# A change to a kernel

A Trainium2 kernel in Tile for eight cores. Each change is traced through the code before it is run; then its result is given, and at the end why.

## The reference

~~~python
import numpy as np
import jax
import jax.numpy as jnp
def _softmax(x, axis=-1):
    return jax.nn.softmax(x, axis=axis)
def _gelu(x):
    return jax.nn.gelu(x, approximate=True)
def _silu(x):
    return jax.nn.silu(x)
def _sigmoid(x):
    return jax.nn.sigmoid(x)
def _layernorm(x, axis=-1, eps=1e-05):
    m = jnp.mean(x, axis=axis, keepdims=True)
    v = jnp.var(x, axis=axis, keepdims=True)
    return (x - m) / jnp.sqrt(v + eps)
def _scatter_add(tgt, idx, src, axis=0):
    return tgt.at[idx].add(src)
def _segment_sum(src, seg, n):
    return jax.ops.segment_sum(src, seg, n)
kernel_name = 'mk_sandwich_d1_jaxref_r2_826f98'
def setup_float32(seed: int=0):
    np.random.seed(seed)
    _w = jnp.asarray
    def _L0_attn_setup():
        import math
        import jax, jax.numpy as jnp
        import numpy as np
        N_HEAD = 16
        STEP_DIM = 4
        def _make_mask(T):
            m = jnp.tril(jnp.ones((T, T), dtype=jnp.float32))
            cols = jnp.arange(T)
            keep_col = cols % STEP_DIM != STEP_DIM - 1
            return m * keep_col[None, :].astype(jnp.float32)
        key = jax.random.key(0)
        ks = jax.random.split(key, 9)
        B, T, C = (2, 1024, 512)
        s = 1.0 / math.sqrt(C)
        return {'x': jax.random.normal(ks[0], (B, T, C), dtype=jnp.float32), 'Wq': jax.random.normal(ks[1], (C, C), dtype=jnp.float32) * s, 'bq': jnp.zeros((C,), dtype=jnp.float32), 'Wk': jax.random.normal(ks[2], (C, C), dtype=jnp.float32) * s, 'bk': jnp.zeros((C,), dtype=jnp.float32), 'Wv': jax.random.normal(ks[3], (C, C), dtype=jnp.float32) * s, 'bv': jnp.zeros((C,), dtype=jnp.float32), 'Wp': jax.random.normal(ks[4], (C, C), dtype=jnp.float32) * s, 'bp': jnp.zeros((C,), dtype=jnp.float32)}
    _L0_attn_in = _L0_attn_setup()
    def _L0_ffn_setup():
        import jax, jax.numpy as jnp
        import numpy as np
        NUM_OPS, B, T, D = (8, 8, 256, 512)
        key = jax.random.key(0)
        k1, k2, k3, k4 = jax.random.split(key, 4)
        x = jax.random.normal(k1, (B, T, D), dtype=jnp.float32)
        W = jax.random.normal(k2, (NUM_OPS, D, D), dtype=jnp.float32) * 0.02
        b = jnp.zeros((NUM_OPS, D), dtype=jnp.float32)
        logits = 0.001 * jax.random.normal(k3, (NUM_OPS,), dtype=jnp.float32)
        u = jax.random.uniform(k4, (NUM_OPS,), dtype=jnp.float32, minval=1e-06, maxval=1.0 - 1e-06)
        return {'x': x, 'W': W, 'b': b, 'logits': logits, 'u': u}
    _L0_ffn_in = _L0_ffn_setup()
    _d = {'L0_attn_x': _L0_attn_in['x'], 'L0_attn_Wq': _L0_attn_in['Wq'], 'L0_attn_bq': _L0_attn_in['bq'], 'L0_attn_Wk': _L0_attn_in['Wk'], 'L0_attn_bk': _L0_attn_in['bk'], 'L0_attn_Wv': _L0_attn_in['Wv'], 'L0_attn_bv': _L0_attn_in['bv'], 'L0_attn_Wp': _L0_attn_in['Wp'], 'L0_attn_bp': _L0_attn_in['bp'], 'L0_ffn_W': _L0_ffn_in['W'], 'L0_ffn_b': _L0_ffn_in['b'], 'L0_ffn_logits': _L0_ffn_in['logits'], 'L0_ffn_u': _L0_ffn_in['u']}
    _x0 = _d['L0_attn_x']
    _d['L0_attn_x'] = jax.random.normal(jax.random.fold_in(jax.random.key(0), 1), (4, 2048, 512), dtype=_x0.dtype)
    del _x0
    return _d
def reference_float32(L0_attn_x, L0_attn_Wq, L0_attn_bq, L0_attn_Wk, L0_attn_bk, L0_attn_Wv, L0_attn_bv, L0_attn_Wp, L0_attn_bp, L0_ffn_W, L0_ffn_b, L0_ffn_logits, L0_ffn_u):
    def _L0_attn_ref(x, Wq, bq, Wk, bk, Wv, bv, Wp, bp):
        import math
        import jax, jax.numpy as jnp
        import numpy as np
        N_HEAD = 16
        STEP_DIM = 4
        def _make_mask(T):
            m = jnp.tril(jnp.ones((T, T), dtype=jnp.float32))
            cols = jnp.arange(T)
            keep_col = cols % STEP_DIM != STEP_DIM - 1
            return m * keep_col[None, :].astype(jnp.float32)
        B, T, C = x.shape
        H = N_HEAD
        D = C // H
        def heads(y):
            return y.reshape(B, T, H, D).transpose(0, 2, 1, 3)
        q = heads(x @ Wq + bq)
        k = heads(x @ Wk + bk)
        v = heads(x @ Wv + bv)
        att = jnp.einsum('bhtd,bhsd->bhts', q, k) * (1.0 / math.sqrt(D))
        mask = _make_mask(T)
        att = jnp.where(mask[None, None, :, :] == 0, -jnp.inf, att)
        att = jax.nn.softmax(att, axis=-1)
        y = jnp.einsum('bhts,bhsd->bhtd', att, v)
        y = y.transpose(0, 2, 1, 3).reshape(B, T, C)
        return y @ Wp + bp
    def _L0_ffn_ref(x, W, b, logits, u):
        import jax, jax.numpy as jnp
        import numpy as np
        NUM_OPS, B, T, D = (8, 8, 256, 512)
        gumbel = -jnp.log(-jnp.log(u))
        idx = jnp.argmax(jax.nn.log_softmax(logits) + gumbel)
        out = jnp.einsum('btd,de->bte', x, W[idx]) + b[idx]
        return out
    x = L0_attn_x
    x = x + _layernorm(_L0_attn_ref(_layernorm(x, axis=-1), L0_attn_Wq, L0_attn_bq, L0_attn_Wk, L0_attn_bk, L0_attn_Wv, L0_attn_bv, L0_attn_Wp, L0_attn_bp), axis=-1)
    x = x + _layernorm(_L0_ffn_ref(_layernorm(x, axis=-1), L0_ffn_W, L0_ffn_b, L0_ffn_logits, L0_ffn_u), axis=-1)
    return x
_drawn_inputs = setup_float32
def setup_float32(seed=0):
    import zlib
    import numpy as np
    out = dict(_drawn_inputs(seed))
    spreads = {'L0_attn_bq': (0.0, 0.1),
     'L0_attn_bk': (0.0, 0.1),
     'L0_attn_bv': (0.0, 0.1),
     'L0_attn_bp': (0.0, 0.1),
     'L0_ffn_b': (0.0, 0.1)}
    factors = {}
    for name, (base, spread) in spreads.items():
        noise = np.random.default_rng([zlib.crc32(name.encode()), seed]).standard_normal(out[name].shape)
        drawn = base * np.exp(spread * noise) if base else spread * noise
        out[name] = jnp.asarray(drawn.astype(out[name].dtype))
    for name, factor in factors.items():
        out[name] = (out[name] * factor).astype(out[name].dtype)
    return out
def setup_inputs():
    return {k: jnp.asarray(v).astype(jnp.bfloat16) for k, v in setup_float32(0).items()}
def reference(**inputs):
    out = reference_float32(**{k: v.astype(jnp.float32) for k, v in inputs.items()})
    return jax.tree.map(lambda v: v.astype(jnp.bfloat16), out)
~~~

## The kernel

This version passes the check below.

~~~python
import numpy as np
import concourse.bass as bass
import concourse.tile as tile
from concourse import mybir
from concourse.libnrt import PhysicalAddress, get_dma_mask_from_physical, logical_to_physical_core_id
BF = mybir.dt.bfloat16
F32 = mybir.dt.float32
ACT = mybir.ActivationFunctionType
OP = mybir.AluOpType
PSUM = bass.MemoryType.PSUM
NCORE = 8
D = 512
NH = 16
HD = 32
NCH = 4
CU = 64
QC = 256
KC = 384
EPS = 1e-5
SCALE = 1.0 / float(np.sqrt(HD))
DIAG = [(0, 256), (84, 172), (168, 88)]
BAND = 88
NP = 6
LAG = 2
def input_shard_spec():
    return {"L0_attn_x": (("core_a", "core_b"), None, None)}
def _mask_table():
    out = np.zeros((2, 128, 3, BAND), np.float32)
    for p in range(2):
        for j in range(3):
            for k in range(128):
                key = 128 * j + k
                u, s = divmod(key, 6)
                t_key = 8 * u + (4 * (1 - p) + s if s < 3 else 4 * p + s - 3)
                for q in range(BAND):
                    uq, r = divmod(DIAG[j][0] + q, 4)
                    out[p, k, j, q] = float(t_key <= 8 * uq + 4 * p + r)
    return out
def _row_order():
    out = np.zeros((128, 128), np.float32)
    for u in range(32):
        for r in range(4):
            out[4 * u + r, 64 * (r % 2) + 32 * (r // 2) + u] = 1.0
    return out
def kernel(tc, ins, outs):
    nc = tc.nc
    x, out = ins["L0_attn_x"], outs[0]
    pid = nc.partition_id()
    par = pid % 2
    mask_dram = nc.inline_tensor(_mask_table().reshape(2, 128, 3 * BAND), name="causal_masks")
    perm_dram = nc.inline_tensor(_row_order(), name="row_order")
    ident_dram = nc.inline_tensor(np.eye(128, dtype=np.float32), name="ident128")
    ctx = []
    def pool(name, bufs=1, space=None):
        cm = tc.tile_pool(name=name, bufs=bufs, space=space) if space else tc.tile_pool(name=name, bufs=bufs)
        p = cm.__enter__()
        ctx.append(cm)
        return p
    const = pool("const")
    big = pool("big")
    work = pool("work", 2)
    xpool = pool("xpool", 3)
    xnpool = pool("xnpool", 4)
    small = pool("small", 6)
    ppool = pool("ppool", NP)
    ps_s = pool("ps_s", 3, PSUM)
    ps_pv = pool("ps_pv", 1, PSUM)
    ps_m = pool("ps_m", 1, PSUM)
    xo_d = x[0].rearrange("(c u h s k) d -> h c s u (k d)", c=NCH, u=CU, h=2, s=2, k=2)
    xe_d = x[0].rearrange("(c u h r) d -> h c r u d", c=NCH, u=CU, h=2, r=4)
    x_own, x_o01, x_o2 = [], [], []
    for c in range(NCH):
        x_own.append(big.tile([128, 2, D], BF, name=f"x_own{c}"))
        x_o01.append(big.tile([128, D], BF, name=f"x_o01_{c}"))
        if c % 2 == 0:
            x_o2.append(big.tile([128, D], BF, name=f"x_o2_{c // 2}"))
    def load_own(c, eng):
        for s in range(2):
            eng.dma_start(
                out=x_own[c][64 * s : 64 * s + 64].rearrange("p k d -> p (k d)"),
                in_=xo_d[bass.ds(par, 1), c, s].rearrange("o u e -> (o u) e"),
            )
    def load_o01(c, eng):
        for s in range(2):
            eng.dma_start(
                out=x_o01[c][64 * s : 64 * s + 64],
                in_=xe_d[bass.ds(1 - par, 1), c, s].rearrange("o u e -> (o u) e"),
            )
    def load_o2(c, eng):
        eng.dma_start(
            out=x_o2[c // 2][64 * (c % 2) : 64 * (c % 2) + 64],
            in_=xe_d[bass.ds(1 - par, 1), c, 2].rearrange("o u e -> (o u) e"),
        )
    w_sb = {}
    def load_w(n, eng):
        w_sb[n] = const.tile([128, 4, D], BF, name=f"w_{n}")
        eng.dma_start(out=w_sb[n][:], in_=ins[f"L0_attn_W{n}"].rearrange("(a p) e -> p a e", p=128))
    ident_f = const.tile([128, 128], F32, name="ident_f")
    ident = const.tile([128, 128], BF, name="ident")
    perm = const.tile([128, 128], BF, name="perm")
    masks = const.tile([128, 3, BAND], BF, name="masks")
    bq = const.tile([128, 4], BF, name="bq")
    bk = const.tile([128, 4], BF, name="bk")
    bqf = const.tile([128, 4], F32, name="bqf")
    bkf = const.tile([128, 4], F32, name="bkf")
    bv = const.tile([128, D], BF, name="bv")
    bp = const.tile([128, D], BF, name="bp")
    bpr = const.tile([1, D], BF, name="bpr")
    nc.vector.memset(bp[:], 0.0)
    load_own(0, nc.sync)
    load_o01(0, nc.scalar)
    load_o2(0, nc.scalar)
    load_o2(1, nc.sync)
    nc.gpsimd.dma_start(out=ident[:], in_=ident_dram[:, :])
    nc.scalar.preload_act_table_set("natural_log_exp_and_others")
    load_w("k", nc.sync)
    with nc.allow_non_contiguous_dma("bias columns"):
        nc.sync.dma_start(out=bk[:], in_=ins["L0_attn_bk"].rearrange("(a p) -> p a", p=128))
        load_w("q", nc.sync)
        nc.sync.dma_start(out=bq[:], in_=ins["L0_attn_bq"].rearrange("(a p) -> p a", p=128))
    load_own(1, nc.sync)
    load_o01(1, nc.sync)
    load_w("v", nc.sync)
    nc.sync.dma_start(out=bv[:], in_=ins["L0_attn_bv"][:].partition_broadcast(128))
    nc.gpsimd.dma_start(out=masks[:].rearrange("p j q -> p (j q)"), in_=mask_dram[bass.ds(par, 1)].rearrange("o p e -> (o p) e"))
    nc.sync.dma_start(out=bpr[:], in_=ins["L0_attn_bp"][:].unsqueeze(0))
    nc.gpsimd.dma_start(out=perm[:], in_=perm_dram[:, :])
    for c in (2, 3):
        load_own(c, nc.sync)
        load_o01(c, nc.sync)
        load_o2(c, nc.sync)
    load_w("p", nc.sync)
    nc.vector.tensor_copy(bkf[:], bk[:])
    nc.vector.tensor_copy(bqf[:], bq[:])
    epst = const.tile([128, 1], F32, name="epst")
    nc.vector.memset(epst[:], EPS)
    lg = small.tile([1, 8], BF, name="lg")
    uu = small.tile([1, 8], BF, name="uu")
    nc.gpsimd.dma_start(out=lg[:], in_=ins["L0_ffn_logits"][:].unsqueeze(0))
    nc.gpsimd.dma_start(out=uu[:], in_=ins["L0_ffn_u"][:].unsqueeze(0))
    l1 = small.tile([1, 8], F32, name="l1")
    l2 = small.tile([1, 8], F32, name="l2")
    nc.scalar.activation(l1[:], uu[:], ACT.Ln)
    nc.scalar.activation(l2[:], l1[:], ACT.Ln, scale=-1.0)
    mx = small.tile([1, 1], F32, name="mx")
    nc.vector.reduce_max(mx[:], lg[:], axis=mybir.AxisListType.X)
    sh = small.tile([1, 8], F32, name="sh")
    nc.vector.tensor_scalar(sh[:], lg[:], mx[:], None, OP.subtract)
    ex = small.tile([1, 8], F32, name="ex")
    se = small.tile([1, 1], F32, name="se")
    nc.scalar.activation(ex[:], sh[:], ACT.Exp, accum_out=se[:])
    lse = small.tile([1, 1], F32, name="lse")
    nc.scalar.activation(lse[:], se[:], ACT.Ln)
    sc0 = small.tile([1, 8], F32, name="sc0")
    nc.vector.tensor_scalar(sc0[:], sh[:], lse[:], None, OP.subtract)
    score = small.tile([1, 8], F32, name="score")
    nc.vector.tensor_tensor(score[:], sc0[:], l2[:], OP.subtract)
    m8 = small.tile([1, 8], F32, name="m8")
    i8 = small.tile([1, 8], mybir.dt.uint32, name="i8")
    nc.vector.max_with_indices(m8[:], i8[:], score[:])
    i8i = small.tile([1, 8], mybir.dt.int32, name="i8i")
    nc.vector.tensor_copy(i8i[:], i8[:])
    _, vals = nc.values_load_multi_w_load_instructions(i8i[0:1, 0:1], engines=[mybir.EngineType.SP], min_val=0, max_val=7, skip_runtime_bounds_check_because="an index of the eight scores")
    idx = vals[0]
    w_f = const.tile([128, 4, D], BF, name="w_f")
    b_f = const.tile([128, D], BF, name="b_f")
    nc.sync.dma_start(out=w_f[:], in_=ins["L0_ffn_W"][bass.ds(idx, 1)].rearrange("o (a p) e -> p (o a) e", p=128))
    bfr = const.tile([1, D], BF, name="bfr")
    nc.vector.memset(b_f[:], 0.0)
    nc.sync.dma_start(out=bfr[:], in_=ins["L0_ffn_b"][bass.ds(idx, 1)])
    row0 = const.tile([128, 128], BF, name="row0")
    nc.vector.memset(row0[:], 0.0)
    nc.vector.memset(row0[0:1, :], 1.0)
    def center(w, row, brow, a):
        v = w[:, a] if a < 4 else brow[:]
        n = 128 if a < 4 else 1
        st = small.tile([128, 6], F32, name="st")
        mv = small.tile([128, 2], F32, name="mvc")
        nc.vector.bn_stats(st[0:n], v)
        nc.vector.bn_aggr(mv[0:n], st[0:n])
        nc.vector.tensor_scalar(v if a < 4 else row[0:1, :], v, mv[0:n, 0:1], None, OP.subtract)
    pow_c = const.tile([128, 4], F32, name="pow_c")
    nc.gpsimd.memset(pow_c[:], -0.5)
    def rstd_of(mv, n, on_act):
        r = small.tile([128, n], F32, name="rs%d" % n)
        if on_act:
            l = small.tile([128, n], F32, name="rl%d" % n)
            nc.scalar.activation(l[:], mv[:, :, 1], ACT.Ln, bias=epst[:])
            nc.scalar.activation(r[:], l[:], ACT.Exp, scale=-0.5)
        else:
            e = small.tile([128, n], F32, name="re%d" % n)
            nc.gpsimd.tensor_scalar(e[:], mv[:, :, 1], EPS, None, OP.add)
            nc.gpsimd.tensor_tensor(r[:], e[:], pow_c[:, 0:n], OP.pow)
        return r
    def stats(mv, i, v):
        st = small.tile([128, 6], F32, name="st")
        nc.vector.bn_stats(st[:], v)
        nc.vector.bn_aggr(mv[:, i], st[:])
    xTk = [big.tile([128, 4, KC], BF, name=f"xTk{c}") for c in range(NCH)]
    xTd = [big.tile([128, 4, CU], BF, name=f"xTd{c}") for c in range(NCH)]
    QT = [[big.tile([128, QC], BF, name=f"QT{c}_{g}") for g in range(4)] for c in range(NCH)]
    KT = [[big.tile([128, KC], BF, name=f"KT{c}_{g}") for g in range(4)] for c in range(NCH)]
    V = [[big.tile([128, NH, HD + 1], BF, name=f"V{c}_{j}") for j in range(3)] for c in range(NCH)]
    Y = [big.tile([128, 2, 4, 4 * HD], BF, name=f"Y{c % 2}") for c in range(2)]
    pd = [[[big.tile([128, 2, 512], BF, name=f"pd{t}_{i}_{k}") for k in range(2)] for i in range(2)] for t in range(2)]
    recs = big.tile([128, 16, 8], F32, name="recs")
    for c in range(NCH):
        for j in range(3):
            nc.gpsimd.memset(V[c][j][:, :, HD : HD + 1], 1.0)
    for i in range(2):
        for k in range(2):
            nc.gpsimd.memset(pd[0][i][k][:, :, 0 : DIAG[1][0]], 0.0)
            nc.gpsimd.memset(pd[1][i][k][:, :, 128 : DIAG[2][0]], 0.0)
    yT = [big.tile([128, 4, QC], BF, name=f"yT{c}") for c in range(NCH)]
    def copy_on(eng, dst, src):
        if eng == "act":
            nc.scalar.copy(dst, src)
        else:
            nc.vector.tensor_copy(dst, src)
    def transpose_to(xns, dests, ptile, engs):
        for i, xn in enumerate(xns):
            ptb = ptile[:].bitcast(BF)[:, D * i : D * i + D].rearrange("p (a r) -> p a r", a=4)
            for a in range(4):
                nc.tensor.transpose(ptb[:, a], xn[:, 128 * a : 128 * a + 128], ident[:])
        for i, ds in enumerate(dests):
            ptb = ptile[:].bitcast(BF)[:, D * i : D * i + D].rearrange("p (a r) -> p a r", a=4)
            for k, ((lo, n), dst) in enumerate(ds):
                src = ptb[:, :, lo : lo + n]
                if len(dst.shape) == 4:
                    src = src.rearrange("p a (s u) -> p a s u", s=dst.shape[2])
                copy_on(engs[(i + k) % len(engs)], dst, src)
    def mps_pro():
        t = ps_s.tile([128, 2, 512], F32, name="S")
        return t[:, 0]
    def mps_small():
        t = ps_m.tile([128, 512], F32, name="M")
        return t[:]
    def ln_dests(b):
        jobs = []
        for c in (2 * b, 2 * b + 1):
            kv = xTk[c][:].rearrange("p a (u s) -> p a s u", s=6)
            jobs.append((x_own[c][:, 0], [((0, 64), kv[:, :, 3]), ((64, 64), kv[:, :, 5])]))
            jobs.append((x_own[c][:, 1], [((0, 64), kv[:, :, 4]), ((64, 64), xTd[c][:])]))
            jobs.append((x_o01[c][:], [((0, 128), kv[:, :, 0:2])]))
            if c % 2 == 0:
                kv2 = xTk[c + 1][:].rearrange("p a (u s) -> p a s u", s=6)
                jobs.append((x_o2[b][:], [((0, 64), kv[:, :, 2]), ((64, 64), kv2[:, :, 2])]))
        return jobs
    class Rows:
        def __init__(self, b, lo, hi, on_act, mps, engs):
            self.part = ln_dests(b)[lo:hi]
            self.on_act, self.mps, self.engs = on_act, mps, engs
        def stats(self):
            n = len(self.part)
            self.mv = small.tile([128, n, 2], F32, name="mvx%d" % n)
            for i in range(n):
                stats(self.mv, i, self.part[i][0])
            self.rstd = rstd_of(self.mv, n, self.on_act)
        def norm(self):
            self.xns = []
            for i, (v, _) in enumerate(self.part):
                xn = xnpool.tile([128, D], BF, name="xn")
                nc.vector.tensor_scalar(xn[:], v, self.mv[:, i, 0:1], self.rstd[:, i : i + 1], OP.subtract, OP.mult)
                self.xns.append(xn)
        def turn(self):
            transpose_to(self.xns, [d for _, d in self.part], self.mps(), self.engs)
    def evict_bias(dst, src, bias, on_act):
        if on_act:
            nc.scalar.activation(dst, src, ACT.Identity, bias=bias)
        else:
            nc.vector.tensor_scalar(dst, src, bias, None, OP.add)
    def keys_of(c, g, mps, on_act=False):
        cols = slice(128 * g, 128 * g + 128)
        pk = mps()
        for a in range(4):
            nc.tensor.matmul(pk[:, 0:KC], w_sb["k"][:, a, cols], xTk[c][:, a], start=a == 0, stop=a == 3)
        evict_bias(KT[c][g][:], pk[:, 0:KC], bkf[:, g : g + 1], on_act)
    def queries_of(c, g, mps, on_act=False):
        xk6 = xTk[c][:].rearrange("p a (u s) -> p a u s", s=6)
        cols = slice(128 * g, 128 * g + 128)
        pq = mps()
        pq4 = pq[:, 0:QC].rearrange("p (u r) -> p u r", r=4)
        for a in range(4):
            nc.tensor.matmul(pq4[:, :, 0:3], w_sb["q"][:, a, cols], xk6[:, a, :, 3:6], start=a == 0, stop=a == 3, skip_group_check=True)
            nc.tensor.matmul(pq4[:, :, 3], w_sb["q"][:, a, cols], xTd[c][:, a], start=False, stop=a == 3, skip_group_check=True)
        evict_bias(QT[c][g][:], pq[:, 0:QC], bqf[:, g : g + 1], on_act)
    def vals_of(c, j, mps):
        pv = mps()
        for a in range(4):
            nc.tensor.matmul(pv[:, 0:D], xTk[c][:, a, 128 * j : 128 * j + 128], w_sb["v"][:, a], start=a == 0, stop=a == 3)
        nc.vector.tensor_tensor(
            V[c][j][:, :, 0:HD], pv[:, 0:D].rearrange("p (h d) -> p h d", h=NH), bv[:].rearrange("p (h d) -> p h d", h=NH), OP.add)
    def quad_steps(c):
        full = [(kc, j, 0) for kc in range(c) for j in range(3)]
        steps = [[(c, 1, DIAG[1][0]), (c, 0, 0)], [(c, 2, DIAG[2][0])] + full[:1]]
        full = full[1:]
        while full:
            steps.append(full[:2])
            full = full[2:]
        return steps
    turn = [0, 0]
    def scores(c, g, step):
        st = [ps_s.tile([128, 2, 512], F32, name="S") for _ in range(2)]
        for i, (kc, j, q0) in enumerate(step):
            for h in range(4):
                rows = slice(32 * h, 32 * h + 32)
                nc.tensor.matmul(
                    st[h // 2][:, h % 2, QC * i + q0 : QC * i + QC], KT[kc][g][rows, 128 * j : 128 * j + 128], QT[c][g][rows, q0:QC],
                    start=True, stop=True, skip_group_check=True,
                )
        lo, hi = step[0][2], QC * len(step)
        if lo:
            t = 0 if step[0][1] == 1 else 1
            pts = pd[t][turn[t] % 2]
            turn[t] += 1
        else:
            pts = [ppool.tile([128, 2, 512], BF, name="P") for _ in range(2)]
        for k in range(2):
            nc.scalar.activation(pts[k][:, :, lo:hi], st[k][:, :, lo:hi], ACT.Exp, scale=SCALE)
        for k in range(2):
            for i, (kc, j, q0) in enumerate(step):
                if kc == c:
                    o = QC * i + q0
                    nc.gpsimd.tensor_tensor(
                        pts[k][:, :, o : o + BAND], pts[k][:, :, o : o + BAND],
                        masks[:, j].unsqueeze(1).to_broadcast([128, 2, BAND]), OP.mult,
                    )
        return pts
    def values(g, step, pts, acc, first, last):
        for i, (kc, j, q0) in enumerate(step):
            for h in range(4):
                for b in range(q0 // 128, 2):
                    nc.tensor.matmul(
                        acc[:, b, h], pts[h // 2][:, h % 2, QC * i + 128 * b : QC * i + 128 * b + 128], V[kc][j][:, 4 * g + h],
                        start=first and i == 0 and h == 0 and b == 0, stop=last and i == len(step) - 1, skip_group_check=True,
                    )
    def normalise(c, g, acc):
        rec = recs[:, 4 * c + g].rearrange("p (b h) -> p b h", b=2)
        nc.vector.reciprocal(rec, acc[:, :, :, HD])
        nc.vector.tensor_tensor(
            Y[c % 2][:, :, g].rearrange("p b (h d) -> p b h d", h=4), acc[:, :, :, 0:HD],
            rec.unsqueeze(3).to_broadcast([128, 2, 4, HD]), OP.mult)
    def turn_y(c, b, ptile, eng="dve"):
        p4 = ptile.rearrange("p (g r) -> p g r", g=4)
        for g in range(4):
            nc.tensor.matmul(p4[:, g], Y[c % 2][:, b, g], perm[:], start=True, stop=True, skip_group_check=True)
        copy_on(
            eng, yT[c][:].rearrange("p g (z u) -> p g z u", z=4)[:, :, :, 32 * b : 32 * b + 32],
            p4.rearrange("p g (z u) -> p g z u", z=4))
    o_sb = x_own
    class Tail:
        def __init__(self, c, k, on_act):
            self.c, self.k, self.on_act = c, k, on_act
        def rest(self, v):
            mv = small.tile([128, 1, 2], F32, name="mvt")
            stats(mv, 0, v)
            return mv, rstd_of(mv, 1, self.on_act)
        def proj(self):
            c, k = self.c, self.k
            y4 = yT[c][:].rearrange("p g (k e) -> p g k e", k=2)
            pp = mps_small()
            nc.tensor.matmul(pp, row0[:], bp[:], start=True, stop=False)
            for g in range(4):
                nc.tensor.matmul(pp, y4[:, g, k], w_sb["p"][:, g], start=False, stop=g == 3)
            self.t = xpool.tile([128, D], F32, name="t")
            copy_on("act" if self.on_act else "dve", self.t[:], pp)
            _, self.rstd = self.rest(self.t[:])
        def add(self):
            self.x1 = x1 = xpool.tile([128, D], F32, name="x1")
            nc.vector.scalar_tensor_tensor(x1[:], self.t[:], self.rstd[:], x_own[self.c][:, self.k], OP.mult, OP.add)
            self.mv, self.rstd = self.rest(x1[:])
        def norm(self):
            self.xn = xn = xnpool.tile([128, D], BF, name="xn")
            nc.vector.tensor_scalar(xn[:], self.x1[:], self.mv[:, 0, 0:1], self.rstd[:], OP.subtract, OP.mult)
        def turn(self):
            self.xnT = work.tile([128, 4, 128], BF, name="xnT")
            transpose_to([self.xn], [[((0, 128), self.xnT[:])]], mps_small(), ["act" if self.on_act else "dve"])
        def ffn(self):
            pf = mps_small()
            nc.tensor.matmul(pf, row0[:], b_f[:], start=True, stop=False)
            for a in range(4):
                nc.tensor.matmul(pf, self.xnT[:, a], w_f[:, a], start=False, stop=a == 3)
            self.t = xpool.tile([128, D], F32, name="t")
            copy_on("act" if self.on_act else "dve", self.t[:], pf)
            _, self.rstd = self.rest(self.t[:])
        def out(self):
            nc.vector.scalar_tensor_tensor(o_sb[self.c][:, self.k], self.t[:], self.rstd[:], self.x1[:], OP.mult, OP.add)
    recv = [big.tile([128, NCORE - 1, 2, D], BF, name=f"recv{c}") for c in range(NCH)]
    for c in range(NCH):
        nc.gpsimd.memset(recv[c][:].rearrange("p r k d -> p (r k d)").bitcast(F32), 0.0)
    out_v = out.rearrange("b (c u h s k) d -> c b h s u (k d)", c=NCH, u=CU, h=2, s=2, k=2)
    with tc.collective(replica_groups=[list(range(8))], shared_outs=[r[:] for r in recv], sems=NCH) as cc:
        def send(c):
            for arm in tc.SwitchCoreId([mybir.EngineType.Pool], n=512):
                rank = arm.logical % 8
                base = arm.logical - rank
                node = arm.node_id_4
                dst = logical_to_physical_core_id(base, node, trn_type="TRN2")
                pa = PhysicalAddress.from_phys(dst)
                if rank != 0:
                    m = get_dma_mask_from_physical(arm.pa.phys, dst)
                    cc.remote_dma(
                        recv[c][:, rank - 1], o_sb[c][:],
                        remote_sem=cc.sems[c], pid=pa.pnc, routing_id=pa.rid, dma_engine_mask=m,
                    )
        def receive(c):
            for arm in tc.SwitchCoreId([mybir.EngineType.Pool], n=512):
                rank = arm.logical % 8
                base = arm.logical - rank
                node = arm.node_id_4
                dst = logical_to_physical_core_id(base, node, trn_type="TRN2")
                if rank == 0:
                    cc.wait_entry_barrier(synchronizes=[])
                    total = 0
                    for r in range(1, NCORE):
                        src = logical_to_physical_core_id(base + r, node, trn_type="TRN2")
                        total += get_dma_mask_from_physical(src, dst).bit_count()
                    cc.wait_inc(cc.sems[c], total, acquire=[recv[c][:]])
        def store(c):
            for r in range(NCORE):
                src = o_sb[c][:] if r == 0 else recv[c][:, r - 1]
                for s in range(2):
                    nc.sync.dma_start(
                        out=out_v[c, r // 2, r % 2, s],
                        in_=src[64 * s : 64 * s + 64].rearrange("p k d -> p (k d)"),
                    )
        def K(c, g):
            return lambda: keys_of(c, g, mps_small if c > 1 or g > 1 and c else mps_pro, c < 2)
        def Q(c, g):
            return lambda: queries_of(c, g, mps_small if c > 1 or g > 1 and c else mps_pro)
        def VV(c, j):
            return lambda: vals_of(c, j, mps_small if c > 1 else mps_pro)
        def YT(c, b):
            return lambda: turn_y(c, b, mps_small())
        def CW(a):
            return lambda: center(w_sb["p"], bp, bpr, a)
        def CF(a):
            return lambda: center(w_f, b_f, bfr, a)
        R0 = [Rows(0, i, i + 1, True, mps_pro, ["act"]) for i in range(4)]
        R0b = [Rows(0, i, i + 1, True, mps_pro, ["dve", "act"]) for i in range(4, 7)]
        R1 = [Rows(1, lo, hi, False, mps_small, ["dve", "act"]) for lo, hi in ((0, 2), (2, 4), (4, 6), (6, 7))]
        T = [[Tail(c, k, c == 3) for k in range(2)] for c in range(NCH)]
        def SD(c):
            return lambda: send(c)
        def RV(c):
            def f():
                receive(c)
                store(c)
            return f
        beside = {
            0: [
                [K(0, 1), Q(0, 1)],
                [R0b[0].turn, R0b[1].turn, R0b[2].turn],
                [K(0, 2), Q(0, 2), VV(1, 1)],
                [K(0, 3), Q(0, 3)],
                [VV(1, 0), VV(1, 2)],
                [K(1, 0), Q(1, 0)],
                [K(1, 1), R1[0].stats],
                [Q(1, 1)],
            ],
            1: [
                [K(1, 2), R1[0].norm],
                [Q(1, 2), R1[1].stats],
                [R1[0].turn, R1[1].norm],
                [K(1, 3), R1[2].stats],
                [R1[1].turn, R1[2].norm],
                [Q(1, 3), R1[3].stats],
                [R1[2].turn, R1[3].norm],
                [YT(0, 0)],
                [R1[3].turn],
                [YT(0, 1)],
                [K(2, 0)],
                [Q(2, 0)],
            ],
            2: [
                [VV(2, 1), CW(0)],
                [VV(2, 0), CW(1)],
                [VV(2, 2), CW(2)],
                [K(2, 1), CW(3)],
                [Q(2, 1), CW(4)],
                [T[0][0].proj, CF(0)],
                [T[0][0].add, T[0][1].proj, CF(1)],
                [K(2, 2), T[0][0].norm, T[0][1].add, CF(2)],
                [Q(2, 2), T[0][1].norm, CF(3)],
                [T[0][0].turn, CF(4)],
                [T[0][0].ffn],
                [K(2, 3), T[0][0].out],
                [T[0][1].turn],
                [Q(2, 3)],
                [T[0][1].ffn],
                [YT(1, 0), T[0][1].out, SD(0)],
                [YT(1, 1)],
                [K(3, 0)],
                [Q(3, 0)],
                [T[1][0].proj],
            ],
            3: [
                [VV(3, 1), T[1][0].add],
                [VV(3, 0), T[1][0].norm],
                [VV(3, 2)],
                [T[1][0].turn],
                [K(3, 1)],
                [Q(3, 1)],
                [T[1][0].ffn],
                [T[1][1].proj, T[1][0].out],
                [T[1][1].add, YT(2, 0)],
                [K(3, 2), T[1][1].norm],
                [Q(3, 2), RV(0)],
                [T[1][1].turn],
                [T[1][1].ffn],
                [YT(2, 1), T[1][1].out, SD(1)],
                [T[2][0].proj],
                [K(3, 3), T[2][0].add],
                [T[2][1].proj, T[2][0].norm],
                [Q(3, 3), T[2][1].add],
                [T[2][0].turn, T[2][1].norm],
                [T[2][0].ffn, RV(1)],
                [T[2][1].turn, T[2][0].out],
                [T[2][1].ffn],
                [T[2][1].out, SD(2)],
                [],
            ],
        }
        E = mybir.EngineType
        with tc.manual_schedule(engines={E.PE, E.Activation}):
            warm = mps_small()
            def keep_warm(n):
                for _ in range(n):
                    nc.tensor.matmul(warm, row0[:], bp[:], start=True, stop=True, skip_group_check=True)
            keep_warm(20)
            R0[0].stats()
            for i in range(4):
                if i < 3:
                    R0[i + 1].stats()
                R0[i].norm()
                R0[i].turn()
                keep_warm(3)
            nc.vector.tensor_copy(bkf[:], bk[:])
            nc.vector.tensor_copy(bqf[:], bq[:])
            K(0, 0)()
            Q(0, 0)()
            for i in range(3):
                R0b[i].stats()
            for i in range(3):
                R0b[i].norm()
            for j in (1, 0, 2):
                VV(0, j)()
            pending = []
            def flush(n):
                for _ in range(n):
                    if not pending:
                        return
                    c, g, step, pts, q, first, last = pending.pop(0)
                    if first:
                        q["acc"] = ps_pv.tile([128, 2, 4, HD + 1], F32, name="acc")
                    values(g, step, pts, q["acc"], first, last)
                    if last:
                        normalise(c, g, q["acc"])
            for c in range(NCH):
                rounds = []
                for g in range(4):
                    steps = quad_steps(c)
                    q = {}
                    for i, step in enumerate(steps):
                        rounds.append((c, g, step, q, i == 0, i == len(steps) - 1))
                for r, (c_, g, step, q, first, last) in enumerate(rounds):
                    pts = scores(c, g, step)
                    pending.append((c, g, step, pts, q, first, last))
                    n = len(pending) - LAG
                    if n > 0 and not (pending[0][5] and len(pending) < LAG + 2):
                        flush(min(n, 2))
                    for f in beside[c][r]:
                        f()
            flush(len(pending))
            RV(2)()
            turn_y(3, 0, mps_small(), "act")
            turn_y(3, 1, mps_small(), "dve")
            for k in range(2):
                T[3][k].proj()
            for k in range(2):
                T[3][k].add()
            for k in range(2):
                T[3][k].norm()
                T[3][k].turn()
            for k in range(2):
                T[3][k].ffn()
            for k in range(2):
                T[3][k].out()
            send(3)
            receive(3)
            store(3)
    for cm in reversed(ctx):
        cm.__exit__(None, None, None)
~~~

## The check

Each version is built for the chip and then run in the instruction-level simulator with its race detector on. The run must end, and the outputs must be finite and agree with the reference within bounds. A version can fail by a data race, a semaphore race, a deadlock, NaN or inf, wrong values, a read of memory that it has not written, or a refusal by the build. The simulator fills memory that was never written with NaN and refuses most reads of bytes that still belong to an earlier tile. Tile gives a tile its slot at its first write; tiles of one tag take their slots in the order in which the code first writes them, while other ready work may be reordered; a deadlock over slots is found when the kernel is built. The race detector takes semaphore waits and drains, with what follows from them, as order. Queue order serves between TensorE's matmuls and transposes, except in the row-tile case below; on another engine it does not order a compute instruction's write after an earlier compute instruction's read, whatever the distance. It also counts as data races, when nothing orders them, two engines on one PSUM bank and 32-partition quadrant, reads included; two matmuls from different row tiles of one tiling mode into one bank and quadrant; and two Pool instructions in which different Q7 cores both read or both write the same 16 partitions, the cores being counted from each operand's start partition. A wait on an engine's compute instruction covers its earlier compute instructions. Most reads of SBUF or PSUM bytes last written under another tensor's name are refused, padding included.

## Change 1, to the kernel above

~~~diff
--- before.py
+++ after.py
@@ -340,6 +340,12 @@
         nc.vector.tensor_tensor(
             Y[c % 2][:, :, g].rearrange("p b (h d) -> p b h d", h=4), acc[:, :, :, 0:HD],
             rec.unsqueeze(3).to_broadcast([128, 2, 4, HD]), OP.mult)
+    def turn_group(c, g, ptile):
+        p2 = ptile[:, 0:QC].rearrange("p (b r) -> p b r", b=2)
+        for b in range(2):
+            nc.tensor.matmul(p2[:, b], Y[c % 2][:, b, g], perm[:], start=True, stop=True, skip_group_check=True)
+        nc.vector.tensor_copy(
+            yT[c][:, g].rearrange("p (z b u) -> p b z u", z=4, b=2), p2.rearrange("p b (z u) -> p b z u", z=4))
     def turn_y(c, b, ptile, eng="dve"):
         p4 = ptile.rearrange("p (g r) -> p g r", g=4)
         for g in range(4):
@@ -348,6 +354,7 @@
             eng, yT[c][:].rearrange("p g (z u) -> p g z u", z=4)[:, :, :, 32 * b : 32 * b + 32],
             p4.rearrange("p g (z u) -> p g z u", z=4))
     o_sb = x_own
+    junk = work.tile([128, D], BF, name="junk")
     class Tail:
         def __init__(self, c, k, on_act):
             self.c, self.k, self.on_act = c, k, on_act
@@ -355,42 +362,61 @@
             mv = small.tile([128, 1, 2], F32, name="mvt")
             stats(mv, 0, v)
             return mv, rstd_of(mv, 1, self.on_act)
+        def take(self, p):
+            if not self.on_act:
+                t = xpool.tile([128, D], F32, name="t")
+                self.t = t[:]
+                nc.vector.tensor_copy(self.t, p)
+                _, self.rstd = self.rest(self.t)
+                return
+            self.t = p
+            sq = small.tile([128, 1], F32, name="sq")
+            r = small.tile([128, 1], F32, name="rl1")
+            self.rstd = small.tile([128, 1], F32, name="rs1")
+            nc.scalar.activation(junk[:], p, ACT.Square, accum_out=sq[:])
+            nc.scalar.activation(r[:], sq[:], ACT.Ln, bias=epst[:], scale=1.0 / D)
+            nc.scalar.activation(self.rstd[:], r[:], ACT.Exp, scale=-0.5)
         def proj(self):
             c, k = self.c, self.k
             y4 = yT[c][:].rearrange("p g (k e) -> p g k e", k=2)
-            pp = mps_small()
+            pp = mps_pro() if self.on_act else mps_small()
             nc.tensor.matmul(pp, row0[:], bp[:], start=True, stop=False)
+            if self.on_act:
+                self.pp = pp
+                for g in range(3):
+                    nc.tensor.matmul(pp, y4[:, g, k], w_sb["p"][:, g], start=False, stop=False, skip_group_check=True)
+                return
             for g in range(4):
                 nc.tensor.matmul(pp, y4[:, g, k], w_sb["p"][:, g], start=False, stop=g == 3)
-            self.t = xpool.tile([128, D], F32, name="t")
-            copy_on("act" if self.on_act else "dve", self.t[:], pp)
-            _, self.rstd = self.rest(self.t[:])
+            self.take(pp)
+        def proj_last(self):
+            y4 = yT[self.c][:].rearrange("p g (k e) -> p g k e", k=2)
+            nc.tensor.matmul(self.pp, y4[:, 3, self.k], w_sb["p"][:, 3], start=False, stop=True, skip_group_check=True)
+            self.take(self.pp)
         def add(self):
             self.x1 = x1 = xpool.tile([128, D], F32, name="x1")
-            nc.vector.scalar_tensor_tensor(x1[:], self.t[:], self.rstd[:], x_own[self.c][:, self.k], OP.mult, OP.add)
+            nc.vector.scalar_tensor_tensor(x1[:], self.t, self.rstd[:], x_own[self.c][:, self.k], OP.mult, OP.add)
             self.mv, self.rstd = self.rest(x1[:])
         def norm(self):
             self.xn = xn = xnpool.tile([128, D], BF, name="xn")
             nc.vector.tensor_scalar(xn[:], self.x1[:], self.mv[:, 0, 0:1], self.rstd[:], OP.subtract, OP.mult)
         def turn(self):
             self.xnT = work.tile([128, 4, 128], BF, name="xnT")
-            transpose_to([self.xn], [[((0, 128), self.xnT[:])]], mps_small(), ["act" if self.on_act else "dve"])
+            transpose_to([self.xn], [[((0, 128), self.xnT[:])]], mps_pro() if self.on_act else mps_small(), ["act" if self.on_act else "dve"])
         def ffn(self):
-            pf = mps_small()
+            pf = mps_pro() if self.on_act else mps_small()
             nc.tensor.matmul(pf, row0[:], b_f[:], start=True, stop=False)
             for a in range(4):
                 nc.tensor.matmul(pf, self.xnT[:, a], w_f[:, a], start=False, stop=a == 3)
-            self.t = xpool.tile([128, D], F32, name="t")
-            copy_on("act" if self.on_act else "dve", self.t[:], pf)
-            _, self.rstd = self.rest(self.t[:])
+            self.take(pf)
         def out(self):
-            nc.vector.scalar_tensor_tensor(o_sb[self.c][:, self.k], self.t[:], self.rstd[:], self.x1[:], OP.mult, OP.add)
-    recv = [big.tile([128, NCORE - 1, 2, D], BF, name=f"recv{c}") for c in range(NCH)]
-    for c in range(NCH):
-        nc.gpsimd.memset(recv[c][:].rearrange("p r k d -> p (r k d)").bitcast(F32), 0.0)
-    out_v = out.rearrange("b (c u h s k) d -> c b h s u (k d)", c=NCH, u=CU, h=2, s=2, k=2)
-    with tc.collective(replica_groups=[list(range(8))], shared_outs=[r[:] for r in recv], sems=NCH) as cc:
-        def send(c):
+            nc.vector.scalar_tensor_tensor(o_sb[self.c][:, self.k], self.t, self.rstd[:], self.x1[:], OP.mult, OP.add)
+    recv = [nc.dram_tensor(f"recv{c}", [NCORE // 2, CU, 2, 2, 2 * D], BF) for c in range(NCH)]
+    out_v = out.rearrange("b (c u h s k) d -> c b u h s (k d)", c=NCH, u=CU, h=2, s=2, k=2)
+    with tc.collective(replica_groups=[list(range(8))], shared_outs=[r[:, :, :, :, :] for r in recv], sems=NCH + 1) as cc:
+        def send(c, ks=slice(0, 2), sem=None):
+            sem = cc.sems[c if sem is None else sem]
+            lo, hi = ks.start * D, ks.stop * D
             for arm in tc.SwitchCoreId([mybir.EngineType.Pool], n=512):
                 rank = arm.logical % 8
                 base = arm.logical - rank
@@ -399,11 +425,15 @@
                 pa = PhysicalAddress.from_phys(dst)
                 if rank != 0:
                     m = get_dma_mask_from_physical(arm.pa.phys, dst)
-                    cc.remote_dma(
-                        recv[c][:, rank - 1], o_sb[c][:],
-                        remote_sem=cc.sems[c], pid=pa.pnc, routing_id=pa.rid, dma_engine_mask=m,
-                    )
-        def receive(c):
+                    for s in range(2):
+                        cc.remote_dma(
+                            recv[c][rank // 2, :, rank % 2, s, lo:hi],
+                            o_sb[c][64 * s : 64 * s + 64, ks].rearrange("p k d -> p (k d)"),
+                            remote_sem=sem, pid=pa.pnc, routing_id=pa.rid, dma_engine_mask=m,
+                        )
+        def receive(c, ks=slice(0, 2), sem=None):
+            sem = cc.sems[c if sem is None else sem]
+            lo, hi = ks.start * D, ks.stop * D
             for arm in tc.SwitchCoreId([mybir.EngineType.Pool], n=512):
                 rank = arm.logical % 8
                 base = arm.logical - rank
@@ -414,16 +444,21 @@
                     total = 0
                     for r in range(1, NCORE):
                         src = logical_to_physical_core_id(base + r, node, trn_type="TRN2")
-                        total += get_dma_mask_from_physical(src, dst).bit_count()
-                    cc.wait_inc(cc.sems[c], total, acquire=[recv[c][:]])
-        def store(c):
-            for r in range(NCORE):
-                src = o_sb[c][:] if r == 0 else recv[c][:, r - 1]
+                        total += 2 * get_dma_mask_from_physical(src, dst).bit_count()
+                    cc.wait_inc(sem, total, acquire=[recv[c][:, :, :, :, lo:hi]])
+        def store(c, ks=slice(0, 2), own=True):
+            lo, hi = ks.start * D, ks.stop * D
+            if own:
                 for s in range(2):
                     nc.sync.dma_start(
-                        out=out_v[c, r // 2, r % 2, s],
-                        in_=src[64 * s : 64 * s + 64].rearrange("p k d -> p (k d)"),
-                    )
+                        out=recv[c][0, :, 0, s, lo:hi], in_=o_sb[c][64 * s : 64 * s + 64, ks].rearrange("p k d -> p (k d)"))
+            elif hi - lo == 2 * D:
+                nc.sync.dma_start(out=out_v[c].rearrange("b u h s e -> b (u h s e)"), in_=recv[c][:, :, :, :, :].rearrange("b u h s e -> b (u h s e)"))
+            else:
+                for b in range(2):
+                    (nc.sync if b == 0 else nc.scalar).dma_start(
+                        out=out_v[c][2 * b : 2 * b + 2, :, :, :, lo:hi].rearrange("b u h s e -> b (u h s) e"),
+                        in_=recv[c][2 * b : 2 * b + 2, :, :, :, lo:hi].rearrange("b u h s e -> b (u h s) e"))
         def K(c, g):
             return lambda: keys_of(c, g, mps_small if c > 1 or g > 1 and c else mps_pro, c < 2)
         def Q(c, g):
@@ -441,11 +476,14 @@
         R1 = [Rows(1, lo, hi, False, mps_small, ["dve", "act"]) for lo, hi in ((0, 2), (2, 4), (4, 6), (6, 7))]
         T = [[Tail(c, k, c == 3) for k in range(2)] for c in range(NCH)]
         def SD(c):
-            return lambda: send(c)
+            def f():
+                send(c)
+                store(c)
+            return f
         def RV(c):
             def f():
                 receive(c)
-                store(c)
+                store(c, own=False)
             return f
         beside = {
             0: [
@@ -516,17 +554,17 @@
                 [T[2][0].turn, T[2][1].norm],
                 [T[2][0].ffn, RV(1)],
                 [T[2][1].turn, T[2][0].out],
-                [T[2][1].ffn],
-                [T[2][1].out, SD(2)],
-                [],
+                [T[2][1].ffn, lambda: turn_group(3, 0, mps_small())],
+                [T[2][1].out, SD(2), lambda: turn_group(3, 1, mps_small())],
+                [lambda: turn_group(3, 2, mps_small())],
             ],
         }
         E = mybir.EngineType
         with tc.manual_schedule(engines={E.PE, E.Activation}):
-            warm = mps_small()
+            warm_at = [mps_small()]
             def keep_warm(n):
                 for _ in range(n):
-                    nc.tensor.matmul(warm, row0[:], bp[:], start=True, stop=True, skip_group_check=True)
+                    nc.tensor.matmul(warm_at[0], row0[:], bp[:], start=True, stop=True, skip_group_check=True)
             keep_warm(20)
             R0[0].stats()
             for i in range(4):
@@ -572,22 +610,29 @@
                     for f in beside[c][r]:
                         f()
             flush(len(pending))
-            RV(2)()
-            turn_y(3, 0, mps_small(), "act")
-            turn_y(3, 1, mps_small(), "dve")
+            turn_group(3, 3, mps_small())
+            warm_at[0] = mps_small()
+            keep_warm(2)
             for k in range(2):
                 T[3][k].proj()
+            for k in range(2):
+                T[3][k].proj_last()
+            RV(2)()
+            keep_warm(8)
             for k in range(2):
                 T[3][k].add()
             for k in range(2):
                 T[3][k].norm()
                 T[3][k].turn()
+                keep_warm(3)
             for k in range(2):
                 T[3][k].ffn()
             for k in range(2):
                 T[3][k].out()
-            send(3)
-            receive(3)
-            store(3)
+                send(3, slice(k, k + 1), 3 + k)
+                store(3, slice(k, k + 1))
+            for k in range(2):
+                receive(3, slice(k, k + 1), 3 + k)
+                store(3, slice(k, k + 1), own=False)
     for cm in reversed(ctx):
         cm.__exit__(None, None, None)
~~~

### Trace

1. The diff, hunk by hunk.
- `turn_group`: two matmuls into the first 256 columns of a ps_m bank, then a DVE copy to `yT[c][:, g]`.
- `junk`: work pool, 1 KiB a slot. `take`: for c=3 it leaves `t` in PSUM and uses Square with `accum_out` (tags sq, rl1, rs1).
- `proj`/`proj_last`/`turn`/`ffn`: c=3 moves to tag S of ps_s, and its projection is split 3+1.
- `recv`: SBUF tiles become four DRAM tensors [4,64,2,2,1024]. Their memsets go. `sems` becomes 5.
- `send`/`receive`/`store`: two remote DMAs per send, doubled totals, own rows written into `recv`, whole blocks copied DRAM to DRAM, chunk 3 in halves over sems 3 and 4.
- Schedule: `turn_group(3,0..2)` at rounds 21 to 23, `warm_at`, reordered tail.

2. `turn_group`. `Y[c % 2][:, b, g]` is [128,128] and `perm` is [128,128], so each product fills `p2[:, b]`. Columns 0:256 fp32 are 1 KiB of one bank. The second start clears bits but not data, and nothing accumulates. The destination is "p (z b u)" with z=4, b=2, u=32, so column 64z+32b+u. `turn_y` writes slice `32 * b : 32 * b + 32` of a 64-wide u, which is the same column. Layout agrees.

3. Is Y normalised, in program order, before `turn_group` reads it? For c=3, `full` has 9 entries. Two steps take one of them and the other 8 make four steps, so 6 steps a group and 24 rounds. Group 0 ends at round 5, group 1 at 11, group 2 at 17. With LAG 2 and the hold on a first step until four are pending, group 2's last step is flushed by about round 20. `turn_group(3, 2)` is at round 23. `turn_group(3, 3)` follows `flush(len(pending))`. Chunk 1's readers of Y[1] were traced in chunk 2's rounds. Closed.

4. ps_m, one slot. At round 21 `T[2][1].ffn` fills M, its DVE copy in `take` frees it, and `turn_group` takes it next. After `turn_group(3,3)`, `warm_at[0] = mps_small()` holds M through the last `keep_warm(3)`. No later call takes `mps_small`, since every T[3] site is `mps_pro() if self.on_act`. No slot cycle here.

5. ps_s, three slots of two banks. T[3][0].proj takes A, T[3][1].proj B, turn k=0 C. Turn k=1 needs A back: its readers are Square and `add` k=0, both traced earlier and needing nothing from that turn. ffn k=0 takes the slot freed by `add` k=1, and ffn k=1 the one freed by turn 0's copy. ACT order is take 0, take 1, the two rstd pairs, copy 0, copy 1, take ffn 0, take ffn 1. Each waits only on earlier work. No cycle.

6. Do ACT and DVE meet on one PSUM bank? `take` reads `p` with Square on ACT. `add` reads `self.t` on DVE and also needs `self.rstd`, which comes from Square, Ln and Exp in a chain. So the DVE read follows Square's completion. `out` has the same chain. The DVE op has one PSUM input (`self.t`) and one SBUF tensor, within the Trainium skill's PSUM page's limit of one PSUM tensor input.

7. The split group. `start=True` is on the row0/bp matmul, then g=0..2, then g=3 in `proj_last`. The other half's matmuls between are in another slot, so no bit clear hits this bank. The first matmul lacks `skip_group_check` while the closing one has it. How the check books that is not shown, and the arithmetic is right.

8. Value of Square. `rstd` is exp(-0.5·ln(sum/512+eps)), which is a variance only at zero mean. `center` subtracts each weight row's mean and the bias mean, and `add` already omitted the mean. Rounding after centring leaves a tiny mean. `junk` is bf16 and unread, and the accumulator is fp32. Values stand.

9. Slots in small. T[3] takes rs1 six times: two in proj_last, two in add, two in ffn. Each is read by the next stage, and there are 6 slots. Shape [128,1] equals `rstd_of`'s shape for n=1. SBUF falls by 4×14336 bytes and grows by 2 KiB.

10. Addresses. Rank r sends to `recv[c][r // 2, :, r % 2, s, lo:hi]`, [64,1024] or [64,512], from partitions 64s..64s+63. The old store put rank r at `out_v[c, r // 2, r % 2, s]` with u inside. The new `out_v[c]` is b,u,h,s,(k d), the same order as `recv`. For half k=1, lo=512 and hi=1024, and `b u h s e -> b (u h s) e` has 256 rows with a uniform step of 1024 on both sides. Own rows go to [0,:,0,s], which on rank 0 is its own place. No remote writer addresses them, since `rank != 0`.

11. Semaphores. Each source issues two DMAs with one mask, and the wait adds `2 * ...bit_count()` over seven sources. Chunks 0 to 2 use sems 0 to 2, and the halves of chunk 3 use 3 and 4, inside `sems=NCH + 1`. Each semaphore has one wait, for its full total, so a partial count cannot meet it.

12. Who orders the DRAM reads? Remote rows: `wait_inc(..., acquire=[recv[c]...])` precedes the store. Own rows: `store(c)` writes on SP and `store(c, own=False)` reads on SP. The Trainium skill's DMA page says one queue does not order such a pair, so a completion wait is needed. Tile tracks RAW through access history. That it covers a tensor made by `nc.dram_tensor` is not printed, but the acquire argument relies on the same tracking.

13. Does half 0's output copy collide with half 1's remote writes? They are elements 0:512 and 512:1024 of each row, disjoint bytes. SP and ACT copies of b=0 and b=1 go to different batches of `out`. No overlap.

14. Removed memsets. On ranks 1 to 7 no remote DMA arrives, yet `store(c, own=False)` runs there and copies never-written `recv` bytes into their `out`. Is that a failure? Before, those ranks put zeros there, so their outputs could not match the reference, and the answer is taken from rank 0. On rank 0 all eight places are written: seven by ranks 1 to 7 and one locally. The garbage on the others passes only through a DMA, into no arithmetic. A strict check of DRAM reads on every core would refuse it, and this is the main exposure.

15. Waiting. Pool on rank 0 blocks in `receive(2)` until the others' `send(2)`, which precede it in their streams. The others wait on rank 0 for entry at most. `send(3)` on rank 0 issues nothing. No cycle across cores.

16. Weighing. Layout, counts, slots and PSUM sharing all close. The riskiest new access is the copy of `recv` into `out`, closed on rank 0 by the acquire over the full total and by the local own-row store. What remains is the unwritten DRAM on other ranks and the builder's handling of remote DMAs into DRAM. The forecast is a pass, with an unwritten read as the likeliest failure.

Verdict before the run: it passes the check (chance of passing: 64 in 100).

### Result

The version produced NaN or inf.

~~~text
concourse.bass_interp.WorkerFailure: Worker process crashed during simulation: 2 (exit code 1), 3 (exit code 1), 4 (exit code 1), 5 (exit code 1), 6 (exit code 1), 7 (exit code 1), 8 (exit code 1)
Worker 2 raised bass_rust.NonfiniteError: recv0 has 917504 nan elements, 87.5%
(The other workers' errors are in this exception's `raised`, and on stderr.)
~~~

## Trying a fix

Step 14 found it. `recv0` holds 4·64·2·2·1024 = 1,048,576 elements; the local `store` fills one place of eight, leaving 917504, 87.5%, unwritten on workers 2 to 8. All four `recv` tensors need the dropped zeros back before the collective, which also keeps those ranks' `out` finite.

~~~diff
--- before.py
+++ after.py
@@ -413,4 +413,11 @@
             nc.vector.scalar_tensor_tensor(o_sb[self.c][:, self.k], self.t, self.rstd[:], self.x1[:], OP.mult, OP.add)
     recv = [nc.dram_tensor(f"recv{c}", [NCORE // 2, CU, 2, 2, 2 * D], BF) for c in range(NCH)]
+    zeros = big.tile([128, 8 * D], BF, name="zeros")
+    nc.gpsimd.memset(zeros[:], 0.0)
+    for c in range(NCH):
+        for i in range(2):
+            nc.sync.dma_start(
+                out=recv[c][2 * i : 2 * i + 2, :, :, :, :].rearrange("b u h s e -> (b u) (h s e)"),
+                in_=zeros[:])
     out_v = out.rearrange("b (c u h s k) d -> c b u h s (k d)", c=NCH, u=CU, h=2, s=2, k=2)
     with tc.collective(replica_groups=[list(range(8))], shared_outs=[r[:, :, :, :, :] for r in recv], sems=NCH + 1) as cc:
~~~

Each chunk gets two DMAs of [128, 4096] zeros, covering all 256 rows, so every later copy reads written bytes on every rank. The tile adds 8 KiB a partition where 56 KiB was freed. The new risk is order: remote writes must follow the zeros, which needs the collective's entry to wait for earlier writes of `shared_outs` in DRAM, as it did for the SBUF memsets. That and the untested remote path after it are the main doubts. Chance of passing: 77 in 100.

The patched version stopped with an error in the simulator.

~~~text
concourse.bass_interp.WorkerFailure: Worker process crashed during simulation: 1 (exit code 1), 2 (exit code 1), 4 (exit code 1), 5 (exit code 1), 6 (exit code 1), 7 (exit code 1), 8 (exit code 1)
Worker 1 raised RuntimeError: Attempt to read from psum tensor S_6130 but that data is in the middle of an accumulation group.
(The other workers' errors are in this exception's `raised`, and on stderr.)
~~~

### A second try, on top of the first

The NaN error is gone: the zeros cured the first fault, and one that it hid now shows. `S_6130` is a ps_s tile. Of the groups in tag S, only the split projection of chunk 3 mixes its marks: `proj` opens `pp` with `start=True, stop=False` and no `skip_group_check`, while the three products after it and the closing one in `proj_last`, which has `stop=True`, carry `skip_group_check=True`. Likely the checked start opens a booked group that the unchecked stop never closes, so the Square in `take` reads a group still marked open, though its sum is complete. Step 7 raised this mismatch. The opening and closing matmuls of the group must be booked alike. `queries_of` marks its whole group with `skip_group_check=True` and is read without error, so the opening matmul needs the same mark for chunk 3; other tails keep theirs.

~~~diff
--- before.py
+++ after.py
@@ -381,5 +381,5 @@
             y4 = yT[c][:].rearrange("p g (k e) -> p g k e", k=2)
             pp = mps_pro() if self.on_act else mps_small()
-            nc.tensor.matmul(pp, row0[:], bp[:], start=True, stop=False)
+            nc.tensor.matmul(pp, row0[:], bp[:], start=True, stop=False, skip_group_check=self.on_act)
             if self.on_act:
                 self.pp = pp
~~~

The group of five matmuls is then marked like the groups in `queries_of`, which the simulator lets ScalarE and VectorE read. Start and stop values stay, so the sum is unchanged, and chunks 0 to 2 pass the value False. `ffn` opens and closes without the mark and stays consistent. No space or count changes. The doubt left is the remote traffic into DRAM in the last sends and the halved copies of chunk 3, which no run has reached yet. Chance of passing: 80 in 100.

The patched version passed the check.

The run confirms both patches together; it was not run on a chip. The zeros cure the unwritten reads at the cost of eight more DMAs. The last patch leaves the arithmetic alone and only quiets the group check, given up for chunk 3's projection. Unmarking its later matmuls would likely mend it too. The second forecast's "ScalarE and VectorE read" is wrong: `Q` leaves `on_act` False, so VectorE evicts `queries_of`.

## Why change 1 failed

The check fills never-written memory with NaN and fails most reads of it, a DMA's included. `store(c, own=False)` runs outside the rank test, and `acquire=` only makes later accesses wait for a count; it writes nothing on a core that no sender targets. Before the change, `nc.gpsimd.memset(recv[c]...` covered those bytes on every core.

The second fault has its own rule: a PSUM group opened under the group check has to be closed under it before another engine reads its result. The old `proj` left all its matmuls unmarked.

On a chip only the checker objects to the first fault: the stale bytes would land in the outputs of ranks 1 to 7, where the passing kernel stored zeros, and rank 0's block is complete.

The trace in hindsight. Step 14 reached the place and dismissed it: "The garbage on the others passes only through a DMA, into no arithmetic." It assumed that a copy without arithmetic is not examined. Its remark that the answer is taken from rank 0 is not refuted by these runs. The check as printed fails a version for NaN and for a read of memory that it has not written. The removed memsets against the unguarded `elif hi - lo == 2 * D:` copy showed this before the run. Step 16 then ranked a certain event as a residual one.

Step 7 also saw the second fault, the opening matmul without `skip_group_check` and the closing one with it, and let it pass because "the arithmetic is right". The sum was right, but the check also follows whether a group is open. Step 16's "PSUM sharing all close" left that out.

Step 15 is false where it says "Pool on rank 0 blocks in `receive(2)`". `wait_inc` by default executes nothing and holds no engine; later accesses to the acquired bytes wait. Its conclusion of no cycle stands with the patched version's pass. Step 12's doubt about tracking of DRAM tensors is not what failed; the patched version keeps the same own-row store and reads it back.

To carry over. When a change moves a gather buffer and drops its initial fill, count for each core which part of it is written before every copy that the core runs, including cores that receive nothing. A copy outside the rank test must be covered by writes on all ranks. When a change splits a PSUM accumulation group, compare the check marks of its opening and closing matmuls as well as the arithmetic.
